# A change to a kernel

A Trainium2 kernel in Tile. Each change is traced through the code before it is run; then its result is given, and at the end why.

## The inputs

From the reference program:

~~~python
kernel_name = 'mk_gnn_preln_d1_gnn_r16_14283c'
_drawn_inputs = setup_inputs
def setup_inputs(seed: int=0):
    np.random.seed(seed)
    _w = jnp.asarray
    def _rec_inputs():
        import jax
        import jax.numpy as jnp
        _gk = jax.random.key(seed)
        x = -0.000202 + 1 * jax.random.normal(jax.random.fold_in(_gk, 1), (6250, 128), jnp.float32)
        src = jax.random.randint(jax.random.fold_in(_gk, 2), (200000,), 0, 6250, jnp.int32)
        dst = jnp.minimum((6250 * jax.random.uniform(jax.random.fold_in(_gk, 3), (200000,)) ** 2.0).astype(jnp.int32), 99999)
        _o = jnp.argsort(dst, stable=True)
        src = src[_o]
        dst = dst[_o]
        return (x, src, dst)
    x, src, dst = _rec_inputs()
    def _L0_gnn_setup():
        import jax, jax.numpy as jnp
        import numpy as np
        N = 3125
        E = 50000
        DIN = 128
        H = 256
        DOUT = 128
        NEG_SLOPE = 0.01
        def _lin(key, din, dout):
            return jax.random.normal(key, (din, dout), jnp.float32) * (1.0 / np.sqrt(din))
        def _sage_conv(x, src, dst, Wl, bl, Wr):
            agg = jax.ops.segment_max(x[src], dst, num_segments=x.shape[0])
            agg = jnp.where(jnp.isfinite(agg), agg, 0.0)
            return agg @ Wl + bl + x @ Wr
        key = jax.random.key(seed)
        ks = jax.random.split(key, 10)
        return {'x': jax.random.normal(ks[0], (N, DIN), jnp.float32), 'edge_index': jax.random.randint(ks[1], (2, E), 0, N, dtype=jnp.int64), 'Wl1': _lin(ks[2], DIN, H), 'bl1': jnp.zeros((H,), jnp.float32), 'Wr1': _lin(ks[3], DIN, H), 'Wl2': _lin(ks[4], H, H), 'bl2': jnp.zeros((H,), jnp.float32), 'Wr2': _lin(ks[5], H, H), 'Wl3': _lin(ks[6], H, DOUT), 'bl3': jnp.zeros((DOUT,), jnp.float32), 'Wr3': _lin(ks[7], H, DOUT)}
    _L0_gnn_all = _L0_gnn_setup()
    _L0_gnn_in = {k: v for k, v in _L0_gnn_all.items() if k in ('Wl1', 'bl1', 'Wr1', 'Wl2', 'bl2', 'Wr2', 'Wl3', 'bl3', 'Wr3')}
    del _L0_gnn_all
    return {'x': x, 'src': src, 'dst': dst, 'L0_gnn_Wl1': _L0_gnn_in['Wl1'], 'L0_gnn_bl1': _L0_gnn_in['bl1'], 'L0_gnn_Wr1': _L0_gnn_in['Wr1'], 'L0_gnn_Wl2': _L0_gnn_in['Wl2'], 'L0_gnn_bl2': _L0_gnn_in['bl2'], 'L0_gnn_Wr2': _L0_gnn_in['Wr2'], 'L0_gnn_Wl3': _L0_gnn_in['Wl3'], 'L0_gnn_bl3': _L0_gnn_in['bl3'], 'L0_gnn_Wr3': _L0_gnn_in['Wr3']}
def setup_inputs(seed=0):
    import zlib
    import numpy as np
    out = dict(_drawn_inputs(seed))
    spreads = {'L0_gnn_bl1': (0.0, 0.27), 'L0_gnn_bl2': (0.0, 0.1), 'L0_gnn_bl3': (0.0, 0.285)}
    factors = {}
    for name, (base, spread) in spreads.items():
        noise = np.random.default_rng([zlib.crc32(name.encode()), seed]).standard_normal(out[name].shape)
        drawn = base * np.exp(spread * noise) if base else spread * noise
        out[name] = jnp.asarray(drawn.astype(out[name].dtype))
    for name, factor in factors.items():
        out[name] = (out[name] * factor).astype(out[name].dtype)
    return out
~~~

## The kernel

This version passes the check below. Parts that the changes do not touch are left out, as marked.

~~~python
import itertools
from contextlib import ExitStack
import concourse.bass as bass
import concourse.tile as tile
from concourse import mybir
from concourse._compat import with_exitstack
from concourse.masks import make_identity
F32 = mybir.dt.float32
F32R = mybir.dt.float32r
BF16 = mybir.dt.bfloat16
I32 = mybir.dt.int32
I16 = mybir.dt.int16
U8 = mybir.dt.uint8
AF = mybir.ActivationFunctionType
OP = mybir.AluOpType
AX = mybir.AxisListType
P = 128
BIG = 2.0**127
EPS = 1e-5
SLOPE = 0.01
# ... lines 21 to 28 stand in the diff
    (12, 10, 9, 8, 8, 7, 6, 6, 6, 5, 5, 4, 4, 4, 3, 3, 3, 2, 2, 1),
    (14, 13, 11, 9, 7, 6, 4, 3),
# ... lines 31 to 34 left out
FOLDS = ((14, 22), (16, 20), (22, 38), (32, 47), (16, 20))
NEAR, FIRST, HI = 20, 30, 11
LISTED = 0
NP = NEAR - LISTED
DEEP = (24, 24, 40, 48, 24)
XL = 4
LESS = {("n", 0): 24, ("n", 20): 40, ("n", 28): 32, ("w", 0): 48, ("w", 4): 32}
WINDOW = (48, 64)
HOT, HOTS, MORE = 1024, 6, 1
IDX, IDX3, PAIRS = 4, 2, 4
EARLY = 44
@with_exitstack
def kernel_body(ctx: ExitStack, tc: tile.TileContext, x, src, dst,
                    Wl1, bl1, Wr1, Wl2, bl2, Wr2, Wl3, bl3, Wr3, out):
    nc = tc.nc
    N, D = x.shape
    (E,) = src.shape
    H = Wl1.shape[1]
    assert D == P and H == 2 * P and Wl3.shape[1] == D
    NT = -(-N // R)
    NG = NT // 2
    TAIL = N - (NT - 1) * R
    assert NT == 50 and 2 * P <= 256
# ... lines 58 to 65 stand in the diff
    assert NT * P <= NONE < LEAF and LEAF + NT * P < PAST < 1 << 15
    WIDE = list(range(VT, HI))
    NARROW = list(range(FIRST, NT)) + list(range(HI, FIRST))
    NW, NN = len(WIDE), len(NARROW)
    GROUPS = (
# ... lines 71 to 75 left out
    EXTRA = [("x", v) for v in range(NV)]
    PLANES = [units + (EXTRA if k == 1 else []) for k, units in enumerate(GROUPS)]
    NK, XK = len(GROUPS), len(GROUPS)
    LISTS = ([("n", i) for i in range(NEAR)],) + GROUPS[1:] + (EXTRA[XL:],)
# ... lines 80 to 83 left out
    NL = len(LISTS)
    assert all(len(CAPS[k]) == len(LISTS[k]) and CAPS[k][0] <= FOLDS[k][0] <= FOLDS[k][1] < DEEP[k] for k in range(NL))
    dram = ctx.enter_context(tc.tile_pool(name="dram", bufs=1, space=bass.MemoryType.DRAM))
    const = ctx.enter_context(tc.tile_pool(name="const", bufs=1))
    psum = ctx.enter_context(tc.tile_pool(name="psum", bufs=1, space=bass.MemoryType.PSUM))
    main = ExitStack()
    keep = main.enter_context(tc.tile_pool(name="keep", bufs=1))
# ... lines 91 to 93 left out
    edge = fields.enter_context(tc.tile_pool(name="edge", bufs=1, side="right"))
    tables = [dram.tile([NT * P + 1, f], F32, name=f"table{i}") for i, f in enumerate(widths)]
# ... lines 96 to 98 left out
    pairs = [None] + [
        [dram.tile([P, 2, 2, f], F32, name=f"pair{i}_{g}") for g in range(NG)]
# ... lines 101 to 103 left out
    best = {
# ... lines 105 to 107 left out
    joined = {f: dram.tile([NV * P + 1, f], F32, name=f"joined{f}") for f in (D, H)}
    cols = dram.tile([P, T], I16, name="cols")
    ODD = [sum(w == "w" for w, _ in units) for units in PLANES]
# ... lines 111 to 119 left out
    def planes(layer, k):
        return [u for u in PLANES[k] if not layer or u[0] != "x" or u[1] < XL]
# ... lines 122 to 128 stand in the diff
        return across0[a // XB][:, a % XB, :] if layer == 0 else across[layer][a, :, :]
    sched = ExitStack()
# ... lines 131 to 138 stand in the diff
        for p0, p1 in parts:
            q.dma_start(t_sb[p0:p1, :], a[p0 * T : p1 * T].rearrange("(p t) -> p t", t=T))
    lanes(nc.scalar, srci, src, ((96, 112), (112, FULL)))
    nc.scalar.dma_start(srci[FULL:, :REST], src[FULL * T :].rearrange("(o t) -> o t", o=1))
    lanes(nc.sync, srci, src, ((0, 96),))
    iota_f = const.tile([P, P], F32, name="iota_f")
    nc.gpsimd.iota(iota_f, pattern=[[1, P]], base=0, channel_multiplier=0,
                   allow_small_or_imprecise_dtypes=True)
    part_f = const.tile([P, 1], F32, name="part_f")
    nc.gpsimd.iota(part_f, pattern=[[0, 1]], base=0, channel_multiplier=1,
                   allow_small_or_imprecise_dtypes=True)
# ... lines 150 to 159 left out
    ident = const.tile([P, P], F32, name="ident")
# ... lines 161 to 169 left out
    floor = const.tile([1, H], F32, name="floor")
    nc.vector.memset(floor, -BIG)
    zeros = const.tile([1, H], F32, name="zeros")
# ... lines 173 to 180 left out
    before = const.tile([P, P], F32, name="before")
    nc.vector.tensor_scalar(before, iota_f, part_f, None, op0=OP.is_gt)
    def load_x(b):
        a0, b1 = b * XB, min((b + 1) * XB, NT - 1)
        if b1 < (b + 1) * XB:
            nc.sync.dma_start(xs[b][:TAIL, XB - 1, :], x[(NT - 1) * R :, :])
        v = x[a0 * R : b1 * R, :].rearrange("(a b) d -> b a d", b=R)
        for p0, p1 in ((0, 96), (96, 112), (112, R)):
            nc.sync.dma_start(xs[b][p0:p1, : b1 - a0, :], v[p0:p1, :, :])
# ... lines 190 to 213 stand in the diff
    nc.tensor.matmul(below_p[:, 0, :], ones, hist, start=True, stop=True)
    nc.tensor.matmul(below_p[:, 1, :], before, hist, start=True, stop=True)
    tot_s = first.tile([P, NT], F32, name="tot_s")
    nc.vector.tensor_copy(tot_s, below_p[:, 0, :])
    win_f = first.tile([P, NT], F32, name="win_f")
# ... lines 219 to 239 left out
    nc.vector.tensor_scalar(used, part_f, float(R), None, op0=OP.is_lt)
# ... lines 241 to 251 left out
    def ln_stats(b):
        st = first.tile([P, XB, 6], F32, tag="st", name="st", bufs=2)
        mv[b] = first.tile([P, XB, 2], F32, tag="mv", name="mv", bufs=2)
        for i in range(XB):
            nc.vector.bn_stats(st[:R, i, :], xs[b][:R, i, :])
        for i in range(XB):
            nc.vector.bn_aggr(mv[b][:R, i, :], st[:R, i, :])
    def ln_root(b):
        rstd[b] = first.tile([P, XB], F32, tag="rstd", name="rstd", bufs=2)
        nc.scalar.activation(rstd[b][:R, :], mv[b][:R, :, 1], AF.Sqrt, bias=eps[:R, :], scale=1.0)
    def ln_factors(b):
        nc.vector.reciprocal(rstd[b][:R, :], rstd[b][:R, :])
        nm[b] = first.tile([P, XB], F32, tag="nm", name="nm", bufs=2)
        nc.vector.scalar_tensor_tensor(
            nm[b][:R, :], mv[b][:R, :, 0], -1.0, rstd[b][:R, :], op0=OP.mult, op1=OP.mult
        )
    def ln_rows(b):
        ln_factors(b)
        for i in range(XB):
            nc.vector.tensor_scalar(
                hs[b % 2][:R, i, :], xs[b][:R, i, :], rstd[b][:R, i : i + 1], nm[b][:R, i : i + 1],
                op0=OP.mult, op1=OP.add,
            )
# ... lines 275 to 277 left out
        prs[b] = pr = first.tile([P, XB // 2, 2, 2, D], F32R, tag="pr0", name="pr0", bufs=2)
        nc.scalar.copy(pr[:, :, :, 0, :], h.rearrange("p (i s) d -> p i s d", s=2))
    def ln_relu(b):
        nc.scalar.activation(hs[b % 2][:R], hs[b % 2][:R], AF.Relu)
        ln_keep(b)
    def ln_rows_relu(b):
        for i in range(XB):
            nc.scalar.activation(
                hs[b % 2][:R, i, :], xs[b][:R, i, :], AF.Relu, bias=nm[b][:R, i : i + 1], scale=rstd[b][:R, i : i + 1]
            )
        ln_keep(b)
    def ln_halves(b):
        pr = prs[b]
        nc.vector.tensor_sub(
            pr[:, :, :, 1, :], hs[b % 2].rearrange("p (i s) d -> p i s d", s=2), pr[:, :, :, 0, :].bitcast(F32)
        )
        nc.sync.dma_start(pairs0[b], pr.bitcast(F32))
    def ln_turn(b):
        h, hT = hs[b % 2], hTb[b % 2]
        for i in range(0, XB, 4):
            m = min(4, XB - i)
            p = psum.tile([P, 4, P], F32, tag="t", bufs=2, name="h0T_p")
            for c in range(m):
                nc.tensor.transpose(p[:, c, :], h[:, i + c, :], ident)
            nc.scalar.copy(hT[:, i : i + m, :R], p[:, :m, :R])
        nc.sync.dma_start(across0[b], hT)
# ... lines 304 to 319 left out
    def places(c0, c1):
        cs = slice(c0, c1)
        nc.vector.tensor_scalar(at_n[:, cs], sums_w[:, cs], 0.5, WIN / 2.0, op0=OP.mult, op1=OP.add)
        nc.vector.scalar_tensor_tensor(at_n[:, cs], win_f[:, cs], float(WIN), at_n[:, cs], op0=OP.mult, op1=OP.add)
        next_p = psum.tile([P, NT], F32, tag="t", bufs=2, name="next_p")
        nc.tensor.matmul(next_p[:, cs], next_m, at_n[:, cs], start=True, stop=True)
        nc.vector.tensor_copy(at_i[:, cs], at_n[:, cs])
        nc.vector.tensor_sub(count_n[:, cs], next_p[:, cs], at_n[:, cs])
        nc.vector.tensor_scalar(count_n[:, cs], count_n[:, cs], 0.0, None, op0=OP.max)
# ... lines 329 to 333 left out
    def row(u):
        w, i = u
        if w == "n":
            n = WINDOW[i >= NEAR]
            o, at = rows_n[:, i, :n], at_i[:, NARROW[i] : NARROW[i] + 1]
        elif i < NW:
            o, at = rows_w[:, i, :], at_i[:, WIDE[i] : WIDE[i] + 1]
        else:
            o, at = rows_w[:, i, :CUT], pos_i[:, i - NW : i - NW + 1]
        nc.gpsimd.indirect_dma_start(
            out=o, out_offset=None, in_=singly, in_offset=bass.IndirectOffsetOnAxis(ap=at, axis=0)
        )
    over = keep.tile([P, 9], F32, name="over")
    bad = keep.tile([P, 2], F32, name="bad")
    def sorted_check():
        shift = first.tile([P, P], F32, name="shift")
        nc.vector.tensor_scalar(shift, iota_f, part_f, 1.0, op0=OP.subtract, op1=OP.is_equal)
        ends_n = first.tile([P, 2], F32, name="ends_n")
        nc.vector.tensor_scalar(ends_n[:, 0:1], dsti[:, T - 1 :], 1.0, None, op0=OP.add)
        nc.vector.tensor_scalar(ends_n[:, 1:2], dsti[:, 0:1], 1.0, None, op0=OP.add)
        last_p = psum.tile([P, 1], F32, tag="t", bufs=2, name="last_p")
        nc.tensor.matmul(last_p, shift, ends_n[:, 0:1], start=True, stop=True)
        falls = first.tile([P, T], F32, tag="c_i", name="falls")
        nc.vector.tensor_tensor(falls[:, 1:], dsti[:, 1:], dsti[:, : T - 1], op=OP.is_lt)
        nc.vector.reduce_sum(bad[:, 1:2], falls[:, 1:], axis=AX.X)
        nc.vector.tensor_tensor(bad[:, 0:1], ends_n[:, 1:2], last_p, op=OP.is_lt)
# ... lines 360 to 372 left out
        nc.tensor.matmul(v_p, before, nrow, start=True, stop=False)
        nc.tensor.matmul(v_p, ones, pre, start=False, stop=True)
        iota_r = first.tile([P, NV * P], F32, tag="xs0", name="iota_r")
# ... lines 376 to 392 left out
        nc.vector.tensor_scalar(each, each, float(CUT), None, op0=OP.min)
# ... lines 394 to 401 left out
            under = first.tile([P, NV * P], F32, tag="xs1", name="under")
# ... lines 403 to 446 left out
    def load_b(b, name, pool):
        t = pool.tile([1, b.shape[0]], F32, name=name)
        nc.sync.dma_start(t, b.rearrange("(o f) -> o f", o=1))
        return t
    wr, wl, bias, bias3 = [], [], [], []
    def load_layer(i, keep_in, pool):
        wr.append(load_w((Wr1, Wr2, Wr3)[i], f"wr{i + 1}", keep_in))
        wl.append(load_w((Wl1, Wl2, Wl3)[i], f"wl{i + 1}", keep_in))
    def split_bias(i, keep_in, pool):
        b = bias[i]
        FO = b.shape[1]
        rest = pool.tile([1, H], F32, tag="rest", name="rest")
        b3 = pool.tile([1, 3, H], BF16, tag="b_parts", name="b_parts", bufs=3)
        nc.vector.tensor_copy(b3[:, 0, :FO], b)
        nc.vector.tensor_sub(rest[:, :FO], b, b3[:, 0, :FO])
        nc.vector.tensor_copy(b3[:, 1, :FO], rest[:, :FO])
        nc.vector.tensor_sub(b3[:, 2, :FO], rest[:, :FO], b3[:, 1, :FO])
        t = keep_in.tile([3, FO], BF16, name=f"bias3_{i}")
# ... lines 465 to 472 stand in the diff
    def more_consts():
        nc.vector.tensor_sub(offd, ones, ident)
        nc.vector.tensor_copy(ident_b, ident)
        nc.vector.tensor_scalar(upto, iota_f, part_f, None, op0=OP.is_ge)
    more_consts()
    turn_w = iter(ORDER)
# ... lines 479 to 547 stand in the diff
            c2, c4 = FOLDS[k]
            most = [
# ... lines 550 to 556 stand in the diff
    def bc(ap, shape):
        return ap.to_broadcast(shape)
    def rows_of(us):
        w, i = us[0]
        assert [u for u in us] == [(w, i + j) for j in range(len(us))]
# ... lines 562 to 580 left out
    def mask_rows(us, S):
        n, W = len(us), width_of(us)
        r = rows_of(us)
        past = S(0, I16, n, W)
        nc.vector.tensor_tensor(
            past, iota_f[:, None, :W].to_broadcast([P, n, W]), count_of(us)[:, :, None].to_broadcast([P, n, W]),
            op=OP.is_ge,
        )
        nc.vector.scalar_tensor_tensor(r[:, :, :W], past, float(PAST), r[:, :, :W], op0=OP.mult, op1=OP.max)
    def flag_rows(us, S):
# ... lines 591 to 597 stand in the diff
            nc.vector.tensor_scalar(ri, r[:, :, :J], float(NONE), None, op0=OP.min)
            nc.vector.tensor_scalar(g, ri, 8, None, op0=OP.arith_shift_right)
            nc.vector.tensor_tensor(b, one[:, None, :].to_broadcast([P, n, J]), g, op=OP.logical_shift_left)
# ... lines 601 to 632 left out
        n, W, most = len(us), width_of(us), DEEP[k]
# ... lines 634 to 653 left out
        nc.vector.reduce_sum(left, there, axis=AX.X)
# ... lines 655 to 659 left out
    def rank_rows(k, S, pool):
# ... lines 661 to 679 left out
        at = pool.tile([P, len(LISTS[0])], F32, tag="rank_f", name="rank_f")
        nc.vector.reduce_sum(at[:, :n], run.rearrange("p v n -> p n v"), axis=AX.X)
        at_r = pool.tile([P, len(LISTS[0])], I32, tag="rank_i", name="rank_i")
        nc.vector.tensor_scalar(at_r[:, :n], at[:, :n], -1.0, None, op0=OP.add)
        lo = pool.tile([P, len(LISTS[0])], I32, tag="rank_lo", name="rank_lo")
# ... lines 685 to 690 stand in the diff
        i = 0
        while i < n:
            w, j = LISTS[k][i]
            us = [(w, j)]
            while i + len(us) < n and LISTS[k][i + len(us)] == (w, j + len(us)) and not (w == "w" and j + len(us) == NW):
                us.append((w, j + len(us)))
            if w != "x" and not (w == "w" and j >= NW):
                nc.vector.tensor_scalar(has[:, : len(us)], count_of(us), 0.0, None, op0=OP.is_le)
                nc.vector.tensor_add(at[:, i : i + len(us)], at[:, i : i + len(us)], has[:, : len(us)])
            i += len(us)
        nc.vector.tensor_scalar(end_i[k], at[:, :n], float(n * P), None, op0=OP.add)
# ... lines 702 to 735 stand in the diff
        n = len(us)
        r = rows_of(us)
        t = S(0, I16, BATCH * n, J).rearrange("p (i u) j -> p i u j", i=BATCH)
        for i in range(BATCH):
            nc.vector.tensor_scalar(
                t[:, i, :, :], r[:, :, :J], ((g0 + i) << 8) | (s << 7), None, op0=OP.bitwise_xor
            )
        w = J
        while w % 4 == 0 and w > 8:
            w //= 2
            nc.vector.tensor_tensor(t[:, :, :, :w], t[:, :, :, :w], t[:, :, :, w : 2 * w], op=OP.min)
        nc.vector.tensor_reduce(
            least.rearrange("p u g -> p g u")[:, g0 : g0 + BATCH, :], t[:, :, :, :w], op=OP.min, axis=AX.X
        )
    stored = [0] * len(GROUPS)
    def lookups(us, least, s, pool, tags=("v", "v8")):
        n = len(us)
        wide = us[0][0] == "w"
# ... lines 754 to 759 left out
        while i < n:
# ... lines 761 to 768 left out
            nc.scalar.copy(part.rearrange("g (c k) -> g c k", k=P), p[:, :m, :])
            at = PLANES[k].index(us[i]) + (ODD[k] if s or us[i][0] != "w" else 0)
            nc.sync.dma_start(idx[k][:, at * P : (at + m) * P], part)
            stored[k] += m * P
# ... lines 773 to 783 stand in the diff
        return (v if dt == F32 else v.bitcast(dt)).rearrange("p (a b) -> p a b", b=b)
    def S_first(i, dt, a, b):
        return view(scratch[i], dt, a, b)
    near = keep.tile([P, 2], F32, name="near")
    nc.vector.scalar_tensor_tensor(near[:, 0:1], part_f, 1.0, used, op0=OP.add, op1=OP.mult)
    for q in range(1, -1, -1):
        nc.vector.tensor_scalar(near[:, q : q + 1], near[:, 0:1], -1.0, -float(q * P), op0=OP.mult, op1=OP.add)
# ... lines 791 to 825 stand in the diff
        hT_p = psum.tile([P, K, P], F32, tag="t", bufs=2, name="hT_p")
        for k in range(K):
            nc.tensor.transpose(hT_p[:, k, :], h[:, k * P : (k + 1) * P], ident)
        hT = hTs[a % len(hTs)]
        nc.scalar.copy(hT[:, :K, :R], hT_p[:, :, :R])
# ... lines 831 to 836 left out
    def keep_halves(layer, a, h, pr):
        if pr is None:
            return
        F = widths[layer]
# ... lines 841 to 878 left out
    def load_pair(layer, sweep, g):
        F = widths[layer]
        at = pair_of(layer, g)
# ... lines 882 to 896 left out
    hots, gone, slots, turn_o = {}, {}, {}, [0]
# ... lines 898 to 905 left out
        t, of = idx_q[layer, k, g], 0
        tag = hot_tag()
        pool, n = (work, HOTS) if tag == "hot" else (later, MORE)
        hot = pool.tile([P, HOT], F32R, tag=tag, name="hot", bufs=n)
# ... lines 910 to 938 left out
    def products(step, s, p):
        layer, k, g, (_, w, c, odd_u) = step
        alone = odd_u is not None
        pr = pair_q[layer, sweep_of[layer, k], g][s]
        K = widths[layer] // P
        c0, pw = next(q for q in parts_of(layer, k) if q[0] <= c < q[0] + q[1] // P)
        hot = hots[layer, k, g, c0, s]
# ... lines 946 to 958 left out
    def maxima(step, s, p, acc):
        layer, k, g, (c, w, _, odd_u) = step
        if widths[layer] // P == 2:
            of, to = p[:, :, :w], acc[:, :, c * P : c * P + w]
        else:
            of, to = p.rearrange("p h c -> p (h c)")[:, :w], acc[:, 0, c * P : c * P + w]
# ... lines 965 to 968 left out
    maxed = []
    SYNC = mybir.DependencyInfo(mybir.DependencyClass.Sync, mybir.DependencyReason.DATA)
    class Listed:
        def __init__(self, layer, k):
# ... lines 973 to 975 left out
            self.to = best[self.F, k]
            self.seq = [(q, j) for q, m in enumerate(CAPS[k]) for j in range(-sum(fold_n[k]) if q == 0 else 0, m)]
            self.n = 4
            self.tiles, self.lets = {}, {}
        def group(self, q, j):
# ... lines 981 to 988 stand in the diff
                return
            assert here_now[0] >= listed_at[self.k]
            self.lets[key] = let = ring.tile([P, 4], I32, tag="let", name="let", bufs=14)
            nc.scalar.activation(let[:, : of.shape[1]], of, AF.Identity, scale=1.0)
# ... lines 993 to 997 left out
        def gather(self, t):
            q, j = self.seq[t]
            b, i = self.block(q, j)
            if i == 0:
                self.tiles[q, b, j < 0] = ring.tile([P, self.B, self.F], F32, tag="g", name="g", bufs=RING)
            _, key, at, final = self.group(q, j)
            let = self.lets.pop(key) if at == self.n - 1 or final else self.lets[key]
            got = nc.gpsimd.indirect_dma_start(
# ... lines 1006 to 1013 stand in the diff
                nc.vector.tensor_max(g[:h, :n, :], g[:h, :n, :], g[:h, w - n : w, :])
                w -= n
        def folded(self, parts, m):
            g, h = self.tiles[0, parts, True], P // parts
# ... lines 1018 to 1028 left out
        def maximum(self, t):
            q, j = self.seq[t]
            if j < 0:
                parts, i = self.block(q, j)
# ... lines 1033 to 1052 left out
    class Node:
# ... lines 1054 to 1077 left out
        def merge(self):
            K = self.K
# ... lines 1080 to 1118 left out
    class Joined:
# ... lines 1120 to 1138 left out
        def merge(self, v):
            K = self.K
# ... lines 1141 to 1149 left out
        def send(self, v):
            K, F = self.K, self.F
            p = psum.tile([P, K, P], F32, tag="t", bufs=2, name="jT_p")
            for i in range(K):
                nc.tensor.transpose(p[:, i, :], self.acc[:, i, v * P : (v + 1) * P], ident)
            t = node.tile([P, H], F32, tag="joined_v", name="joined_v", bufs=1)
            nc.scalar.copy(t[:, :F], p.rearrange("p k f -> p (k f)"))
            nc.sync.dma_start(joined[F][v * P : (v + 1) * P, :], t[:, :F])
    steps, begins, ends_at = [], [], {}
    SWEEPS = {0: ((0,), (1,), (2,), (3,)), 1: ((0, 1), (2,), (3,)), 2: ((0, 1), (2,), (3,))}
    sweep_of = {(layer, k): i for layer in range(3) for i, ks in enumerate(SWEEPS[layer]) for k in ks}
    for layer in range(3):
# ... lines 1162 to 1181 left out
    def plan(t, rank, f):
        agenda.setdefault((t, rank), []).append(f)
    LET, FRESH, TURN, MAXIMA, REST, LINEAR, MERGE, SOONER, GATHER, FETCH = range(10)
    LEAD = 2
    accs = {}
    def S_acc(i, dt, a, b):
        return view(acc_t[i // 2][:, 1, i % 2 * 12 * P :], dt, a, b)
# ... lines 1189 to 1200 stand in the diff
        for part in [list(p) for _, p in itertools.groupby(us, key=lambda u: u[0])]:
            chores.append((2.0, lambda part=part: mask_rows(part, S_acc)))
            chores.append((len(part) * (1.6 if part[0][0] == "w" else .5), lambda part=part: flag_rows(part, S_acc)))
            for i in range(0, len(part), 4):
                chores.append((len(part[i : i + 4]) * DEEP[k] / 18, lambda k=k, i0=i0 + i, p=part[i : i + 4]: pick_rows(k, i0, p, S_acc)))
# ... lines 1206 to 1210 left out
    def late_lookups(us, s):
        got = {}
        for g0 in range(0, NG, BATCH):
            def part(g0=g0):
                if g0 == 0:
                    got[0] = made.tile([P, len(us), NG], I16, tag="least", name="least", bufs=2)
# ... lines 1217 to 1219 left out
    parts_at = [0]
# ... lines 1221 to 1228 left out
    cuts = -(-len(LISTS[2]) // 8)
# ... lines 1230 to 1239 left out
    def spread(n0, n1, t0, t1):
        total, done = sum(c for c, _ in chores[n0:n1]), 0.0
        for n in range(n0, n1):
            c, f = chores[n]
            t = t0 + int((t1 - t0) * done / total)
            plan(t, MAXIMA, f)
            chore_us[t] = chore_us.get(t, 0.0) + c
# ... lines 1247 to 1257 stand in the diff
        end = begins[layer + 1]
# ... lines 1259 to 1264 left out
        layer, k, g, (_, w, _, odd_u) = steps[t]
# ... lines 1266 to 1275 left out
    for t in range(len(steps)):
        clock.append(clock[-1] + step_us(t))
    def room(t):
        us = clock[t + 1] - clock[t]
        return max(us - 1.25 * node_n.get(t, 0), 0.3 * us)
# ... lines 1281 to 1287 stand in the diff
    for layer in range(3):
        b0, end = begins[layer], begins[layer + 1]
        lists_ = [early_list if (layer, k) == (0, 0) else Listed(layer, k) if layer or k < NK else None for k in range(NL)]
        early = 0 if layer else EARLY
        turn = ends_at[layer, 2] - DELAY[layer]
        whens = []
        t0, t1 = max(b0 + 2, rows_at), end - 1 - SOON
        alone = len(SWEEPS[layer][-1]) == 1
        items = [(k, t) for k in ((0, 1, XK, 2, 3) if layer else range(NK)) for t in range(len(lists_[k].seq))]
        alone = alone and layer > 0
        if alone:
# ... lines 1299 to 1303 left out
            items = items[:mid] + own[:cut] + [q for q in items if q[0] == 2] + own[cut:]
            parted = len(items) - (len(own) - cut)
        for part, t0, t1 in (((items[:parted], t0, turn), (items[parted:], turn, t1)) if alone else ((items, t0, t1),)):
# ... lines 1307 to 1312 left out
            for i in range(n):
                while total[t + 1] <= total[-1] * i / n:
                    t += 1
                whens.append(t0 + t)
        done_at, at, now = [0] * NL, 0, BEHIND_US
        for i, (k, t) in enumerate(items):
# ... lines 1319 to 1325 stand in the diff
                    now = over_at = now + POOL_US
                at = max(at, min(step_at(over_at + LAND_US) + 1, t1 + SOON))
            if whens[i] is not None:
                plan(max(whens[i] - LEAD, 0), LET, lambda li=li, t=t: li.release(t))
                plan(whens[i], GATHER, lambda li=li, t=t: li.gather(t))
                if layer:
                    at = max(at, whens[i] + (SOON if k == NK - 1 and not (alone and i < parted) else DELAY[layer]))
# ... lines 1333 to 1341 left out
        def stages(ta, key, make, after=(3, 4, 5, 6)):
# ... lines 1343 to 1346 left out
            ):
                plan(ta + d, rank, lambda stage=stage: getattr(accs[key], stage)())
        for k in range(NK):
            t0 = max(ends_at[layer, k], done_at[k] + gap, done_at[XK] + gap if k == 1 else 0) + 1
            if k == 1:
# ... lines 1352 to 1358 stand in the diff
                    plan(t0 + 4 + 2 * v, MERGE, lambda key=key, v=v: accs[key].merge(v))
                for i in range(widths[layer] // P):
                    plan(t0 + 19 + i, MERGE, lambda key=key, i=i: accs[key].scan(i))
                for v in range(NV):
# ... lines 1363 to 1372 left out
            t0 = max(t0, late + 1)
# ... lines 1374 to 1380 left out
    for layer, k, g, _ in steps:
# ... lines 1382 to 1386 left out
    for i, (layer, k, g, (_, w, c, _)) in enumerate(steps):
        at_step.setdefault((layer, k, g, c), i)
    jobs_h = []
    for i, (layer, sweep, g) in enumerate(order):
# ... lines 1391 to 1396 left out
    def load_until(i):
        def tiles(j):
            ks = SWEEPS[order[j][0]][order[j][1]]
            return len([k for k in ks if k < NK - 1]), len([k for k in ks if k == NK - 1])
        while loaded[0] < len(order):
            used = [sum(x) for x in zip(*(tiles(j) for j in range(i, loaded[0] + 1)))]
            if used[0] > IDX or used[1] > IDX3:
                return
            layer, sweep, g = order[loaded[0]]
            for k in SWEEPS[layer][sweep]:
                load_idx(layer, k, g)
            loaded[0] += 1
# ... lines 1409 to 1414 left out
    def make_hots(t, most):
        while jobs_h and most and jobs_h[0][0] <= t + LOOK and hot_free(t):
            most -= 1
            _, i, job = jobs_h.pop(0)
# ... lines 1419 to 1429 stand in the diff
    made = making.enter_context(tc.tile_pool(name="made", bufs=1, side="right"))
    acc_t = [work.tile([P, 2, n * P], F32, name=f"acc{i}") for i, n in enumerate((NP + len(GROUPS[3]), NV + len(GROUPS[2])))]
    ACC = ((0, 0), (1, 0), (1, NV), (0, NP))
    def cut_off(i):
# ... lines 1434 to 1439 stand in the diff
        here = None
# ... lines 1441 to 1449 left out
        if t < len(steps):
            st = steps[t]
            layer, k, g, _ = st
            if (layer, k) not in accs:
                i, o = ACC[k]
                accs[layer, k] = acc_t[i][:, : widths[layer] // P, o * P : (o + len(GROUPS[k])) * P]
            here = (st,)
        def act(*ranks):
            for r in ranks:
# ... lines 1459 to 1465 stand in the diff
            products(before_[0], 0, p)
            both, alone = sides(before_[0][2]) == 2, before_[0][3][3] is not None
            if alone:
# ... lines 1469 to 1475 stand in the diff
                products(before_[0], 1, p)
# ... lines 1477 to 1487 left out
    nc.vector.reduce_sum(falls_s, falls_p, axis=AX.X)
# ... lines 1489 to 1495 left out
def general_path(tc, psum, dram, const, x, src, dst, wl, wr, biases, ones, ident, iota_f, part_f, upto, out):
    nc = tc.nc
    N, D = x.shape
    (E,) = src.shape
    H = wl[0].shape[2]
    NA = -(-N // P)
    FULL = E // T
    REST = E - FULL * T
    with tc.tile_pool(name="all", bufs=1) as edges, tc.tile_pool(name="each", bufs=2) as work:
        bias = []
# ... lines 1506 to 1524 left out
        nc.vector.tensor_scalar(below, iota_f, part_f, None, op0=OP.is_lt)
# ... lines 1526 to 1603 left out
        nc.vector.reduce_sum(run, tmp, axis=AX.X)
# ... lines 1605 to 1625 left out
        tables = [dram.tile([NA * P, f], F32, name=f"g_table{i}") for i, f in enumerate((D, H, H))]
# ... lines 1627 to 1649 left out
        for layer in range(3):
            F = tables[layer].shape[1]
            K, FO = wl[layer].shape[1:]
# ... lines 1653 to 1744 left out
    got = tuple(r.results[0][f"out_{i}_dram"] for i in range(len(_OUTS)))
    return got[0]
~~~

## The check

Each version is built for the chip and then run in the instruction-level simulator with its race detector on. The run must end, and the outputs must be finite and agree with the reference within bounds. A version can fail by a data race, a semaphore race, a deadlock, NaN or inf, wrong values, a read of memory that it has not written, or a refusal by the build. The simulator fills memory that was never written with NaN and refuses most reads of bytes that still belong to an earlier tile. Tile gives a tile its slot at its first write; tiles of one tag take their slots in the order in which the code first writes them, while other ready work may be reordered; a deadlock over slots is found when the kernel is built.

## Change 1, to the kernel above

~~~diff
--- before.py
+++ after.py
@@ -21,8 +21,8 @@
 R = 127
 T = 1573
 CUT = 64
-CB = 40
-WIN = 400
+CB, CN = 40, 32
+WIN, WINS = 200, 8
 LEAF = 1 << 14
 VT, NV = 3, 8
 CAPS = (
@@ -58,8 +58,8 @@
     FULL = E // T
     REST = E - FULL * T
     assert FULL == P - 1 and 0 < REST and E + P <= P * T
-    assert E % (4 * WIN) == 0
-    NS = E // (4 * WIN)
+    assert E % (WINS * WIN) == 0
+    NS = E // (WINS * WIN)
     widths = (D, H, H)
     NONE = NG << 8
     PAST = 125 << 8
@@ -122,7 +122,10 @@
     FW = [len(planes(1, k)) * P if k else DW[k] for k in range(len(GROUPS))]
     OW = [n * P for n in ODD]
     far = [dram.tile([P, NG, FW[k]], U8, name=f"far{k}") for k in range(len(GROUPS))]
-    picks = [dram.tile([len(LISTS[k]) * P, DEEP[k]], I16, name=f"picks{k}") for k in range(NL)]
+    RAGGED = []
+    for k in range(NL):
+        ms = [FOLDS[k][1], *CAPS[k][1:]]
+        RAGGED.append([(sum(ms[:q]), m) for q, m in enumerate(ms)])
     def pair_of(layer, g):
         return pairs0[2 * g // XB][:, g % (XB // 2)] if layer == 0 else pairs[layer][g]
     def across_of(layer, a):
@@ -131,8 +134,8 @@
     sched.enter_context(tc.manual_schedule())
     setup = ExitStack()
     first = setup.enter_context(tc.tile_pool(name="first", bufs=1))
-    samples = first.tile([NS, 4], I32, name="samples")
-    nc.sync.dma_start(samples, dst.rearrange("(p k w) -> p k w", k=4, w=WIN)[:, :, 0])
+    samples = first.tile([NS, WINS], I32, name="samples")
+    nc.sync.dma_start(samples, dst.rearrange("(p k w) -> p k w", k=WINS, w=WIN)[:, :, 0])
     srci = first.tile([P, T], I32, tag="ends", name="srci")
     nc.vector.memset(srci[96:, REST:], 0)
     def lanes(q, t_sb, a, parts):
@@ -190,24 +193,24 @@
     BLOCKS = list(range(NT // XB - 1, -1, -1))
     for b in BLOCKS:
         load_x(b)
-    s_t = first.tile([NS, 4], I32, name="s_t")
+    s_t = first.tile([NS, WINS], I32, name="s_t")
     nc.vector.tensor_scalar(s_t, samples, 129, 64, op0=OP.mult, op1=OP.add)
     nc.vector.tensor_scalar(s_t, s_t, 14, None, op0=OP.arith_shift_right)
-    s_c = first.tile([NS, 4], F32, name="s_c")
+    s_c = first.tile([NS, WINS], F32, name="s_c")
     nc.vector.tensor_copy(s_c, s_t)
-    s_r = first.tile([NS, 4], F32, name="s_r")
+    s_r = first.tile([NS, WINS], F32, name="s_r")
     nc.vector.scalar_tensor_tensor(s_r, s_c, -float(R), samples, op0=OP.mult, op1=OP.add)
-    is_r = first.tile([NS, 4, P], BF16, name="is_r")
+    is_r = first.tile([NS, WINS, P], BF16, name="is_r")
     nc.vector.tensor_tensor(
-        is_r, iota_f[:NS, None, :].to_broadcast([NS, 4, P]), s_r[:, :, None].to_broadcast([NS, 4, P]), op=OP.is_equal
+        is_r, iota_f[:NS, None, :].to_broadcast([NS, WINS, P]), s_r[:, :, None].to_broadcast([NS, WINS, P]), op=OP.is_equal
     )
-    is_c = first.tile([NS, 4, NT], BF16, name="is_c")
+    is_c = first.tile([NS, WINS, NT], BF16, name="is_c")
     nc.vector.tensor_tensor(
-        is_c, iota_f[:NS, None, :NT].to_broadcast([NS, 4, NT]), s_c[:, :, None].to_broadcast([NS, 4, NT]), op=OP.is_equal
+        is_c, iota_f[:NS, None, :NT].to_broadcast([NS, WINS, NT]), s_c[:, :, None].to_broadcast([NS, WINS, NT]), op=OP.is_equal
     )
     hist_p = psum.tile([P, NT], F32, tag="t", bufs=2, name="hist_p")
-    for k in range(4):
-        nc.tensor.matmul(hist_p, is_r[:, k, :], is_c[:, k, :], start=(k == 0), stop=(k == 3))
+    for k in range(WINS):
+        nc.tensor.matmul(hist_p, is_r[:, k, :], is_c[:, k, :], start=(k == 0), stop=(k == WINS - 1))
     hist = first.tile([P, NT], F32, name="hist")
     nc.vector.tensor_copy(hist, hist_p)
     below_p = psum.tile([P, 2, NT], F32, tag="t", bufs=2, name="below_p")
@@ -465,8 +468,8 @@
         for k in range(3):
             nc.sync.dma_start(t[k : k + 1, :], b3[:, k, :FO])
         bias3.append(t)
-    ORDER = list(range(FIRST, NT)) + list(range(VT)) + list(range(VT, FIRST))[::-1]
-    AHEAD = NEAR + VT
+    HALF = FIRST + NP // 2
+    ORDER = list(range(FIRST, HALF)) + list(range(VT)) + list(range(HALF, NT)) + list(range(VT, FIRST))[::-1]
     offd = const.tile([P, P], F32, name="offd")
     ident_b = const.tile([P, P], BF16, name="ident_b")
     upto = const.tile([P, P], F32, name="upto")
@@ -479,69 +482,23 @@
     def some(n):
         for c in itertools.islice(turn_w, n):
             window(c)
-    ln_stats(4)
-    ln_stats(3)
-    some(9)
-    ln_root(4)
-    ln_rows(4)
-    some(4)
-    ln_root(3)
-    ln_stats(2)
-    ln_rows(3)
-    some(3)
-    ln_relu(4)
-    some(3)
-    ln_root(2)
-    some(1)
-    ln_turn(4)
-    some(3)
-    places(FIRST, NT)
-    places(0, VT)
-    for i in range(NEAR):
-        row(("n", i))
-    ln_relu(3)
-    ln_halves(4)
-    ln_turn(3)
-    ln_rows(2)
-    ln_stats(1)
-    ln_halves(3)
-    ln_relu(2)
-    ln_turn(2)
-    ln_root(1)
-    ln_factors(1)
-    ln_stats(0)
-    ln_rows_relu(1)
-    ln_halves(2)
-    ln_root(0)
-    ln_factors(0)
-    ln_turn(1)
-    ln_halves(1)
-    ln_rows_relu(0)
-    sorted_check()
-    ln_turn(0)
-    ln_halves(0)
-    some(NT - AHEAD)
-    load_layer(0, const, first)
-    for i, b in enumerate((bl1, bl2, bl3)):
-        bias.append(load_b(b, f"b{i + 1}", first))
-    for layer in range(3):
-        nc.sync.dma_start(tables[layer][0:1, :], floor[:, : widths[layer]])
-    for (f, k), s in best.items():
-        n = len(LISTS[k]) * P
-        nc.sync.dma_start(s[n : n + 1, :], floor[:, :f])
-        nc.sync.dma_start(s[n + 1 :, :], zeros[:, :f])
-    for f, s in joined.items():
-        nc.sync.dma_start(s[NV * P :, :], zeros[:, :f])
-    ell = [keep.tile([P, len(LISTS[k]), DEEP[k]], I16, name=f"ell{k}") for k in range(NL)]
+    ell = [keep.tile([P, sum(RAGGED[k][-1])], F32, name=f"ell{k}") for k in range(NL)]
     fold_n = [(-(-(c2 - CAPS[k][0]) // 2), -(-(c4 - c2) // 4)) for k, (c2, c4) in enumerate(FOLDS)]
-    fold = [keep.tile([P, sum(fold_n[k])], I16, name=f"fold{k}") for k in range(NL)]
+    fold = [keep.tile([P, sum(fold_n[k])], F32, name=f"fold{k}") for k in range(NL)]
+    moved = {0: ident}
+    for d in (32, 64, 96):
+        moved[d] = const.tile([P, P], F32, name=f"moved{d}")
     end_i = [keep.tile([P, len(LISTS[k])], I32, name=f"end_i{k}") for k in range(NL)]
     picked = [edge.tile([P, len(LISTS[k]), DEEP[k]], I16, name=f"picked{k}") for k in range(NL)]
     to_i = [edge.tile([P, len(LISTS[k])], I32, name=f"to_i{k}") for k in range(NL)]
+    lane_f = edge.tile([P, len(LISTS[0])], F32, name="lane_f")
+    block_f = edge.tile([P, len(LISTS[0])], F32, name="block_f")
     left_n = [edge.tile([P, len(LISTS[k])], F32, name=f"left_n{k}") for k in range(NL)]
     down = [const.tile([P, DEEP[k] + 1], F32, name=f"down{k}") for k in range(NL)]
     lim = [const.tile([P, DEEP[k]], F32, name=f"lim{k}") for k in range(NL)]
     def list_consts():
+        for d in (32, 64, 96):
+            nc.vector.tensor_scalar(moved[d], iota_f, part_f, float(d), op0=OP.subtract, op1=OP.is_equal)
         for k in range(NL):
             m = DEEP[k]
             nc.vector.tensor_scalar(down[k], iota_f[:, : m + 1], -1.0, float(m), op0=OP.mult, op1=OP.add)
@@ -550,7 +507,6 @@
                 P * sum(c >= v for c in CAPS[k]) if v <= CAPS[k][0] else P // 2 if v <= c2 else P // 4 if v <= c4 else 0
                 for v in range(m, 0, -1)
             ]
-            nc.vector.memset(fold[k], 0)
             for n, g in itertools.groupby(range(m), key=lambda i: most[i]):
                 g = list(g)
                 nc.vector.memset(lim[k][:, g[0] : g[-1] + 1], float(n))
@@ -591,7 +547,7 @@
         n, W = len(us), width_of(us)
         r = rows_of(us)
         wide = us[0][0] == "w"
-        J = CUT if wide else CB
+        J = CUT if wide else CB if us[0][1] >= NEAR else CN
         b = S(3, I32, n, J)
         if wide:
             ri, g, o, seen = (S(i, I32, n, J) for i in (0, 1, 2, 1))
@@ -685,6 +641,8 @@
         nc.vector.tensor_scalar(lo[:, :n], at_r[:, :n], P - 1, None, op0=OP.bitwise_and)
         nc.vector.tensor_scalar(at_r[:, :n], at_r[:, :n], 7, None, op0=OP.arith_shift_right)
         nc.vector.scalar_tensor_tensor(to_i[k], lo[:, :n], float(n), at_r[:, :n], op0=OP.mult, op1=OP.add)
+        nc.vector.tensor_copy(lane_f[:, :n], lo[:, :n])
+        nc.vector.tensor_copy(block_f[:, :n], at_r[:, :n])
         has = pool.tile([P, len(LISTS[0])], F32, tag="rank_h", name="rank_h")
         nc.vector.tensor_scalar(has[:, :n], left_n[k], 0.0, None, op0=OP.is_gt)
         nc.vector.scalar_tensor_tensor(at[:, :n], to_i[k], -float(n * P), has[:, :n], op0=OP.add, op1=OP.mult)
@@ -702,34 +660,51 @@
         nc.vector.tensor_tensor(sums[:, 0, : V - 1], p[:, 1, : V - 1], lim[k], op=OP.is_gt)
         o = k if k < NK else 4 + k
         nc.vector.reduce_sum(over[:, o : o + 1], sums[:, 0, : V - 1], axis=AX.X)
-    sent = {k: [] for k in range(NL)}
-    gap_t = const.tile([P, 1], F32, name="gap_t")
-    def send_row(k, i):
-        nc.gpsimd.memset(gap_t, 0.0)
-        s = nc.gpsimd.indirect_dma_start(
-            out=picks[k], out_offset=bass.IndirectOffsetOnAxis(ap=to_i[k][:, i : i + 1], axis=0),
-            in_=picked[k][:, i, :], in_offset=None,
+    def parts_of_list(k, most):
+        n, width_k = len(LISTS[k]), sum(RAGGED[k][-1])
+        m = min(n, most // max(P, width_k))
+        m = -(-n // -(-n // m))
+        return [range(i, min(i + m, n)) for i in range(0, n, m)]
+    def place(k, us, S, at):
+        n, W = len(us), sum(RAGGED[k][-1])
+        of = slice(us[0], us[-1] + 1)
+        hot, data = S(at[0], F32, n, P), S(at[1], F32, n, W)
+        nc.vector.tensor_tensor(
+            hot, iota_f[:, None, :].to_broadcast([P, n, P]), lane_f[:, of, None].to_broadcast([P, n, P]), op=OP.is_equal
         )
-        for j in sent[k]:
-            tc.declare_no_dep(s.ins, j.ins, reason="rows are disjoint")
-        sent[k].append(s)
-    def load_ell(k):
-        n = len(LISTS[k])
-        rows = picks[k].rearrange("(p q) m -> p q m", q=n)
-        nc.sync.dma_start(ell[k], rows)
+        for q, (o, m) in enumerate(RAGGED[k]):
+            nc.vector.scalar_tensor_tensor(
+                data[:, :, o : o + m], block_f[:, of, None].to_broadcast([P, n, m]), float(q), picked[k][:, of, :m],
+                op0=OP.is_equal, op1=OP.mult,
+            )
+        return hot, data
+    def gather_rows(k, us, hot, data):
+        W = sum(RAGGED[k][-1])
+        p = psum.tile([P, 512], F32, tag="t", bufs=2, name="ell_p")
+        for i in range(len(us)):
+            nc.tensor.matmul(p[:, :W], hot[:, i, :], data[:, i, :], start=(i == 0), stop=(i == len(us) - 1))
+        if us[0] == 0:
+            nc.scalar.copy(ell[k], p[:, :W])
+        else:
+            nc.vector.tensor_add(ell[k], ell[k], p[:, :W])
+    def fold_rows(k):
+        p = psum.tile([P, sum(fold_n[k])], F32, tag="t", bufs=2, name="fold_p")
         to, c0 = 0, CAPS[k][0]
         for parts, m, c1 in ((2, fold_n[k][0], FOLDS[k][0]), (4, fold_n[k][1], FOLDS[k][1])):
             h = P // parts
-            for i in range(parts):
-                a, b = c0 + i * m, min(c0 + (i + 1) * m, c1)
-                if a < b:
-                    nc.sync.dma_start(fold[k][i * h : (i + 1) * h, to : to + b - a], rows[:h, 0, a:b])
+            cuts = [(i * h, c0 + i * m, min(c0 + (i + 1) * m, c1)) for i in range(parts)]
+            cuts = [(d, a, b) for d, a, b in cuts if a < b]
+            for j, (d, a, b) in enumerate(cuts):
+                nc.tensor.matmul(
+                    p[:, to : to + b - a], moved[d][:h, :], ell[k][:h, a:b], start=(j == 0), stop=(j == len(cuts) - 1)
+                )
             to, c0 = to + m, c1
+        nc.scalar.copy(fold[k], p)
     def window_check():
         for i, (c0, c1, n) in enumerate(
             ((FIRST, NT, WINDOW[0]), (HI, FIRST, WINDOW[1]), (VT, HI, 2 * CUT))
         ):
-            t = first.tile([P, NT], F32, name="past_window")
+            t = made.tile([P, NT], F32, name="past_window")
             nc.vector.tensor_scalar(t[:, : c1 - c0], count_n[:, c0:c1], float(n), None, op0=OP.is_gt)
             nc.vector.reduce_sum(over[:, 5 + i : 6 + i], t[:, : c1 - c0], axis=AX.X)
     def expand(us, J, g0, s, least, S):
@@ -773,11 +748,7 @@
             i += m
     BATCH = 5
     assert NG % BATCH == 0
-    sizes = (2400, 1200, 1200, 1200)
-    scratch = [
-        first.tile([P, n], F32, tag=tag, name=f"scratch{i}", bufs=1 + (i == 0))
-        for i, (n, tag) in enumerate(zip(sizes, ("pr0", "hs0", "hs1", "hTb0")))
-    ]
+    scratch = [first.tile([P, n], F32, name=f"scratch{i}") for i, n in enumerate((1000, 400, 400, 400))]
     def view(flat, dt, a, b):
         n = a * b // (2 if dt == I16 else 1)
         v = flat[:, :n]
@@ -791,35 +762,87 @@
     beyond = keep.tile([P, 1], F32, name="beyond")
     nc.vector.tensor_scalar(beyond, near[:, 1:2], -1.0, None, op0=OP.mult)
     L0 = LISTS[0]
+    half = NP // 2
     list_consts()
-    half = NP // 2
+    for i, b in enumerate((bl1, bl2, bl3)):
+        bias.append(load_b(b, f"b{i + 1}", first))
+    ln_stats(4)
+    ln_stats(3)
+    some(6)
+    ln_root(4)
+    some(1)
+    ln_root(3)
+    some(6)
+    ln_rows(4)
+    places(FIRST, HALF)
+    for i in range(half):
+        row(("n", i))
+    places(0, VT)
+    some(5)
+    ln_relu(4)
+    ln_rows(3)
+    ln_stats(2)
+    some(5)
+    ln_turn(4)
+    ln_root(2)
+    ln_halves(4)
+    ln_relu(3)
+    ln_rows(2)
+    ln_stats(1)
+    ln_root(1)
     mask_rows(L0[:half], S_first)
     flag_rows(L0[:half], S_first)
+    places(HALF, NT)
+    for i in range(half, NEAR):
+        row(("n", i))
+    some(6)
+    ln_turn(3)
+    ln_halves(3)
     pick_rows(0, 0, L0[:half], S_first)
-    places(VT, FIRST)
+    some(4)
+    ln_relu(2)
+    ln_factors(1)
+    ln_stats(0)
+    ln_root(0)
+    some(6)
+    ln_turn(2)
+    ln_rows_relu(1)
+    ln_halves(2)
+    ln_factors(0)
+    some(6)
+    ln_turn(1)
+    ln_rows_relu(0)
     mask_rows(L0[half:NP], S_first)
     flag_rows(L0[half:NP], S_first)
+    ln_halves(1)
+    pick_rows(0, half, L0[half:NP], S_first)
+    some(NT)
+    ln_turn(0)
+    least = first.tile([P, NP, NG], I16, name="least_a")
+    for g0 in range(0, NG, BATCH):
+        expand(L0[:half], CN, g0, 0, least[:, :half, :], S_first)
+    for g0 in range(0, NG, BATCH):
+        expand(L0[half:NP], CN, g0, 0, least[:, half:, :], S_first)
+    lookups(L0[:NP], least, 0, first, ("hs0", "hs1"))
+    ln_halves(0)
+    places(VT, FIRST)
     for i in range(NEAR, NN):
         row(("n", i))
-    for i in range(NW):
-        row(("w", i))
-    pick_rows(0, half, L0[half:NP], S_first)
-    rank_rows(0, S_first, first)
-    for i in range(len(L0)):
-        send_row(0, i)
-    load_ell(0)
+    load_layer(0, const, first)
+    for i in range(3):
+        split_bias(i, const, first)
+    for layer in range(3):
+        nc.sync.dma_start(tables[layer][0:1, :], floor[:, : widths[layer]])
+    for (f, k), s in best.items():
+        n = len(LISTS[k]) * P
+        nc.sync.dma_start(s[n : n + 1, :], floor[:, :f])
+        nc.sync.dma_start(s[n + 1 :, :], zeros[:, :f])
+    for f, s in joined.items():
+        nc.sync.dma_start(s[NV * P :, :], zeros[:, :f])
+    sorted_check()
     rows_v = virtual()
     next(rows_v)
-    least = first.tile([P, NP, NG], I16, name="least_a")
-    for g0 in range(0, NG, BATCH):
-        if g0 == 2 * BATCH:
-            next(rows_v, None)
-            for v in range(NV):
-                row(("w", NW + v))
-        expand(L0[:NP], CB, g0, 0, least, S_first)
-    lookups(L0[:NP], least, 0, first, ("xs0", "xs1"))
-    for i in range(3):
-        split_bias(i, const, first)
+    next(rows_v, None)
     def halves(layer, a, h):
         F = widths[layer]
         K = F // P
@@ -981,8 +1004,8 @@
             if j < 0:
                 i, m = j + sum(fold_n[self.k]), sum(fold_n[self.k])
                 return fold[self.k][:, i : min(i + self.n, m)], (q, True, i // self.n), i % self.n, i == m - 1
-            m = CAPS[self.k][q]
-            return ell[self.k][:, q, j : min(j + self.n, m)], (q, False, j // self.n), j % self.n, j == m - 1
+            m, o = CAPS[self.k][q], RAGGED[self.k][q][0]
+            return ell[self.k][:, o + j : o + min(j + self.n, m)], (q, False, j // self.n), j % self.n, j == m - 1
         def release(self, t):
             of, key, at, _ = self.group(*self.seq[t])
             if at:
@@ -1006,8 +1029,9 @@
                 out=self.tiles[q, b, j < 0][:, i, :], out_offset=None, in_=tables[self.layer],
                 in_offset=bass.IndirectOffsetOnAxis(ap=let[:, at : at + 1], axis=0),
             )
-            if maxed:
-                tc.add_manual_dep(got.ins, maxed[-1].ins.name, SYNC, reason="gathers keep to the steps")
+            behind = 1 if self.layer else 4
+            if len(maxed) >= behind:
+                tc.add_manual_dep(got.ins, maxed[-behind].ins.name, SYNC, reason="gathers keep to the steps")
         def halve(self, g, h, w):
             while w > 1:
                 n = w // 2
@@ -1189,12 +1213,17 @@
     chores = []
     here_now, listed_at = [0], {0: 0}
     sends_at = {}
-    def send(k):
-        for j in range(len(LISTS[k])):
-            send_row(k, j)
-    def load(k):
-        load_ell(k)
+    def known(k):
+        fold_rows(k)
         listed_at[k] = here_now[0]
+    def move(k, t):
+        for us in parts_of_list(k, 12 * P):
+            got = []
+            plan(t, MAXIMA, lambda us=us, got=got: got.extend(place(k, us, S_acc, (1, 3))))
+            plan(t + 1, MAXIMA, lambda us=us, got=got: gather_rows(k, us, *got))
+            t += 2
+        plan(t, MAXIMA, lambda: known(k))
+        return t
     def late_rows(k):
         us = LISTS[k]
         i0 = 0
@@ -1247,11 +1276,9 @@
             done += c
             if n in sends_at:
                 k = sends_at[n]
-                plan(t + 3, MAXIMA, lambda k=k: send(k))
-                plan(t + 9, MAXIMA, lambda k=k: load(k))
-                loaded_in[k] = t + 9
+                loaded_in[k] = move(k, t + 1)
     loaded_in = {}
-    for (n0, n1), (t0, t1) in zip(itertools.pairwise(parts_at), ((0, 54), (55, 108), (110, 172))):
+    for (n0, n1), (t0, t1) in zip(itertools.pairwise(parts_at), ((5, 54), (55, 108), (110, 172))):
         spread(n0, n1, t0, t1)
     node_n = {}
     for layer in range(3):
@@ -1281,7 +1308,7 @@
     def step_at(us):
         return max(t for t in range(begins[1]) if clock[t] <= max(us, 0.0))
     DELAY = (8, 6, 6)
-    POOL_US, LAND_US, BEHIND_US = 1.34, 12.0, 62.0
+    POOL_US, LAND_US, BEHIND_US = 1.26, 12.0, 75.0
     SOON = 4
     rows_at = 1
     early_list = Listed(0, 0)
@@ -1319,7 +1346,7 @@
             li = lists_[k]
             if layer == 0:
                 if whens[i] is None:
-                    over_at = 10 + 1.25 * i
+                    over_at = 24 + 1.25 * i
                 else:
                     now = max(now, clock[loaded_in[k] + 3] if k in loaded_in else now)
                     whens[i] = min(step_at(now), t1)
@@ -1352,7 +1379,7 @@
                 key = (layer, "joined")
                 def start(key=key, layer=layer):
                     accs[key] = Joined(layer, accs[layer, 1])
-                plan(t0, MAXIMA, start)
+                plan(t0, LET, start)
                 for v in range(NV):
                     plan(t0 + 2 * v, FETCH, lambda key=key, v=v: accs[key].fetch(v))
                     plan(t0 + 3 + 2 * v, MAXIMA, lambda key=key, v=v: accs[key].join(v))
@@ -1419,11 +1446,6 @@
             load_until(i)
             one_hot(*job)
     LOOK = 6
-    soon = early_list
-    for t in range(EARLY):
-        soon.release(t)
-        soon.gather(t)
-    window_check()
     setup.close()
     work = main.enter_context(tc.tile_pool(name="work", bufs=1))
     making = ExitStack()
@@ -1434,6 +1456,22 @@
         nc.vector.memset(acc_t[0][:, i, (NP - 1) * P + KEPT : NP * P], -BIG)
     cut_off(0)
     pair_until(0)
+    load_until(0)
+    halves_of = list(zip(parts_of_list(0, 12 * P), ((1, 3), (0, 2)), strict=True))
+    rank_rows(0, S_acc, made)
+    placed = [place(0, us, S_acc, at) for us, at in halves_of]
+    for (us, _), got in zip(halves_of, placed):
+        gather_rows(0, us, *got)
+    fold_rows(0)
+    for t in range(EARLY):
+        early_list.release(t)
+        early_list.gather(t)
+        if t == 5:
+            for v in range(NV):
+                row(("w", NW + v))
+    for i in range(NW):
+        row(("w", i))
+    window_check()
     before_ = None
     open_later = []
     for t in range(max(max(agenda)[0] + 1, len(steps) + 1)):
@@ -1459,7 +1497,7 @@
                 for f in agenda.get((t, r), ()):
                     f()
         put_off_until(t)
-        act(LET, FRESH, TURN)
+        act(LET, FETCH, FRESH, TURN)
         make_hots(t, 1 if t else HOTS)
         if before_:
             p = psum.tile([P, 2, 512], F32, tag="pg", name="pg", bufs=3)
@@ -1469,7 +1507,7 @@
                 maxima(before_[0], 0, p, accs[before_[0][:2]])
             if alone and both:
                 p = psum.tile([P, 2, 512], F32, tag="pg", name="pg", bufs=3)
-        act(MAXIMA, REST, LINEAR, MERGE, SOONER, GATHER, FETCH)
+        act(MAXIMA, REST, LINEAR, MERGE, SOONER, GATHER)
         make_hots(t, HOTS + MORE)
         if before_:
             if both:
~~~

### Trace

1. The hunks, in order.
- Constants: `CN = 32`, `WIN, WINS = 200, 8`, and `NS` follows.
- `picks` in DRAM goes; `RAGGED` holds column offsets per list block.
- `samples`, `s_t`, `s_c`, `s_r`, `is_r`, `is_c` go from 4 to `WINS` columns; `hist_p` takes 8 matmuls.
- `ORDER` is split at `HALF`; the setup sequence is removed here and rewritten lower down.
- `ell` and `fold` become F32; `moved`, `lane_f`, `block_f` are new; the memset of `fold` goes.
- `flag_rows` uses `CN` for near units.
- `rank_rows` copies the lane and block numbers.
- `send_row` and `load_ell` become `place`, `gather_rows`, `fold_rows` (PSUM tag `t`); `past_window` moves to `made`.
- `scratch` gets its own tags and 1000/400/400/400 words.
- The new setup order has `lookups(..., first, ("hs0", "hs1"))` followed by `ln_halves(0)`.
- `Listed.group` uses the ragged offset; in layer 0 a gather now depends on the fourth-newest maximum instead of the newest.
- `move` replaces `send` and `load`; some timings change; `start` goes to `LET` and `FETCH` runs earlier.
- List 0 and the early gathers move past `setup.close()`.

2. Sampling. E = 200000 and 8·200 = 1600 divides it, so `NS` = 125, within 128 lanes. The eight matmuls start at k = 0 and stop at k = 7, in one group on one bank. `at_n` uses `WIN` in both lines. This closes.

3. Window order. `HALF` = 30 + 10 = 40, so `ORDER` begins 30..39, 0..2, 40..49. Before `places(FIRST, HALF)` there are 6 + 1 + 6 = 13 windows, exactly 30..39 and 0..2, which also covers `places(0, VT)`. Ten more come before `places(HALF, NT)`, making 23. Then 6 + 4 + 6 + 6 = 22 and `some(NT)` takes the last 5 of 27 before `places(VT, FIRST)`. Each column is sampled before it is placed.

4. Does the list still come out the same? For list 0, `ms` = 22, 10, 9, 8, 8, 7, 6, 6, 6, 5, 5, 4, 4, 4, 3, 3, 3, 2, 2, 1, total 118, under 512 fp32 of one bank. `parts_of_list(0, 1536)`: m = min(20, 1536 // 128) = 12, evened to 10, so ranges 0..9 and 10..19. The strict zip with two entries matches. `hot` is 1280 words and `data` 1180. The offset between `S_acc` halves is 1536, so (1, 3) and (0, 2) do not overlap. `rank_rows` gives the source rows distinct ranks, so no two share both lane and block, and every destination cell receives one nonzero term at most; small integers are exact in fp32. `start=(i == 0)` opens and `stop` closes each group, and the second half is added by VectorE with one PSUM input.

5. Fold without its memset. List 0 has `fold_n` = (1, 2). Part one uses d = 0 and 64 with columns 12 and 13. Part two uses d = 0, 32, 64, 96 with columns 14..21 two at a time. The j = 0 matmul uses all 128 columns of `moved[0]` or its first h rows, so it writes all 128 partitions of its columns with zeros outside the block; later ones accumulate. The second group's start clears bits of the bank, not data, as the Trainium skill's PSUM page states, and the first group has finished. `moved[d]` is 1 where column = partition + d, the right direction. All of `p` is written before `nc.scalar.copy(fold[k], p)`.

6. Late lists. `place` and `gather_rows` run a step apart with S 1 and 3. `expand` and `mask_rows` take S 0, where a narrow batch of 8 needs 5·8·40/2 = 800 words and a wide one 1280, below 1536. `flag_rows` uses other scratch indices too, so a flag chore between the two would spoil `hot`; the chore order stands in left-out lines. `known` sets `listed_at`, and gathers begin at least three steps later, with `LET` two before, so the assert closes.

7. Scratch. `mask_rows` needs 10·48/2 = 240 words; `flag_rows` needs 10·32 = 320 in S 3; `expand` needs 5·10·32/2 = 800 in S 0. All fit. The views in `pick_rows` are left out.

8. LayerNorm slots. `pr0` has two slots: pr 4 is finished by `ln_halves(4)` before `ln_relu(3)`; pr 3 by `ln_halves(3)` before `ln_relu(2)`; pr 2 by `ln_halves(2)` before `ln_rows_relu(0)`. `mv`, `rstd` and `nm` have two slots each, and each older block's `ln_rows` or factors precede the third allocation. Hence these rotate in program order.

9. What of the tags given to `lookups`? The new text is `lookups(L0[:NP], least, 0, first, ("hs0", "hs1"))` and the next line is `ln_halves(0)`. That function reads `hs[b % 2].rearrange(...)`, which for b = 0 is `hs[0]`. `ln_rows` writes `hs[b % 2]` with no new tile, so `hs[0]` appears to be one tile kept for blocks 4, 2 and 0. The old scratch tags "pr0", "hs0", "hs1", "hTb0" point to `hs0` being its tag in `first`.

10. Follow the slot. A lookup tile of tag `hs0` gets its slot at its first write, after the older tile is released. The release needs all its accessors, including the `tensor_sub` in `ln_halves(0)`. That subtraction stands after the lookup in the code. `sched.enter_context(tc.manual_schedule())` is in force, so if written order holds, the lookup's write waits for a read queued behind it: a cycle over slots. In the old code `lookups` used `xs0`, `xs1` after every LayerNorm reader had been issued. If the builder were free to move the ready subtraction ahead, the cycle would vanish. The allocation inside `lookups` is left out, but its `tags` parameter replaces "v" and "v8".

11. Remaining places. `start` at `LET` precedes `FETCH` in `act(LET, FETCH, FRESH, TURN)`, so `accs[key]` exists. `row(("w", i))` after `setup.close()` reads `at_i` and `pos_i`, whose pools are left out. `past_window` is in `made`, which is open by then.

12. Weighing. The arithmetic of sampling, placing and folding closes. The most definite fault is step 10: `hs0` is claimed before its last reader in written order, which the build would meet as a slot deadlock. It is uncertain only through reordering and the unseen allocation. Scratch overlap in step 6 and pool lifetimes in step 11 rank below it. The forecast is a deadlock at the build.

Verdict before the run: it deadlocks (chance of passing: 42 in 100).

### Result

The version deadlocked.

~~~text
DeadlockException: Deadlock detected!
Tile v_1343 (needed by I-1344, InstTensorScalarPtr from kernel.py::730) is waiting for a slot of tag 'hs0' of pool 'first' (bufs=1); all of that tag's slots are held by hs0_290.
If the tiles on a line above must be live at the same time, raise bufs= for their tag or give some of them another tag.
  line 1780, in kernel: with _tile.TileContext(nc) as tc:
~~~

## Trying a fix

Step 10 found it: `v_1343`, tag `hs0`, needed by I-1344 at line 730, waits for `hs0_290`, which `ln_halves(0)` still has to read behind `lookups`. That reader must be issued first; moving it keeps the tags and space. `ln_halves(1)` already precedes for `hs1`.

~~~diff
--- before.py
+++ after.py
@@ -824,6 +824,6 @@
     for g0 in range(0, NG, BATCH):
         expand(L0[half:NP], CN, g0, 0, least[:, half:, :], S_first)
+    ln_halves(0)
     lookups(L0[:NP], least, 0, first, ("hs0", "hs1"))
-    ln_halves(0)
     places(VT, FIRST)
     for i in range(NEAR, NN):
~~~

With `ln_turn(0)` and `ln_halves(0)` both ahead of `lookups`, no printed reader of `hs[0]` remains behind the new tile, and the tile can be released. The move adds no tile and no bytes; the pair tile of block 0 was already made by `ln_rows_relu(0)`. The remaining risk is a fault the deadlock hid, in left-out slot users or in the moved list 0 and its gathers. The printed arithmetic of those closes, so a pass is more likely. Chance of passing: 82 in 100.

The patched version passed the check.

The pass confirms the cycle over `hs0` and shows nothing else that the check refuses; the patched version was not run on a chip. The patch cures the fault: it swaps two calls and keeps every part of the change. It gives up only the written order that put the lookup ahead of block 0's subtraction and store. Handing `lookups` the tags `("xs0", "xs1")` again is another place to mend; no run tested it.

## Why change 1 failed

The deciding rule is how Tile releases a tile: a slot stays held until the tile's last accessor, so under `tc.manual_schedule()` a claimant that needs the tag's only slot (bufs=1) and is written before that accessor on the same engine waits for work behind it. Before the change, `lookups` was given `("xs0", "xs1")`, and the `scratch` tiles claimed `hs0` only after `ln_halves(0)`.

On a chip. The build stops while the instructions are being ordered, so no program exists and nothing reaches a chip.

The trace in hindsight. The forecast was right, and steps 9 and 10 decided it. Step 10 left open whether the builder might move the subtraction ahead, and whether the unseen allocation in `lookups` uses `tags`; the message settles both. Step 6's bound holds: `S_acc(1, ...)` starts 12·128 = 1536 words into the plane, so 800 and 1280 words at S 0 stay below it. Steps 4 and 6 did not size the upper halves, S 1 and S 3, whose lengths depend on `len(GROUPS[3])` and `len(GROUPS[2])` in left-out lines. Steps 6, 7 and 11 rested partly on left-out lines; the patched version passes with those lines unchanged.

To carry over. When a new tile has to take the slot of an older tile of its tag under manual scheduling, find the older tile's last access, including accesses hidden in helper functions, and check that it is issued before the new tile's first write.
